# A change to a kernel

A Trainium2 kernel in raw Bass. Each change is traced through the code before it is run; then its result is given, and at the end why.

## The inputs

The reference program's inputs, by name, type and shape:

~~~text
x: float32 [128, 32, 512]
itok_B_1_14: int32 [128]
itok_B_0_15: int32 [128]
L0_cond_weight: float32 [16, 512, 512]
L0_attn_Wq: float32 [512, 512]
L0_attn_Wk: float32 [512, 128]
L0_attn_Wv: float32 [512, 128]
L0_attn_Wo: float32 [512, 512]
L0_cond2_weights: float32 [16, 32, 32]
L0_ffn_W_base: float32 [512, 512]
L0_ffn_b_base: float32 [512]
L0_ffn_W_gate: float32 [8, 512]
L0_ffn_A: float32 [8, 16, 512]
L0_ffn_B: float32 [8, 512, 16]
~~~

## The kernel

This version passes the check below. Parts that the changes do not touch are left out, as marked.

~~~python
from contextlib import ExitStack
import numpy as np
import concourse.bass as bass
from concourse import mybir
F32 = mybir.dt.float32
F32R = mybir.dt.float32r
BF16 = mybir.dt.bfloat16
I32 = mybir.dt.int32
U32 = mybir.dt.uint32
ALU = mybir.AluOpType
ACT = mybir.ActivationFunctionType
X = mybir.AxisListType.X
P = 128
NB, T, D = 128, 32, 512
KC = D // P
NA = 16
SPT = P // T
NT = NB // SPT
ST = (NB + NA * (SPT - 1)) // SPT
NSLOT = ST * SPT
KV, G, HD = 8, 4, 16
HALF = HD // 2
NQ, NKV = KV * G * HD, KV * HD
NQK = NQ + NKV
NQKV = NQ + 2 * NKV
E, R = 8, 16
ER = E * R
NF = D + ER + E
VW = HD + 1
XB = 4
NEG = -1.0e30
ROPE_BASE = 500000.0
# ... lines 33 to 60 left out
    at, where = 0, {}
# ... lines 62 to 65 left out
def build(nc, x, xt, ids_a, ids_m, wcond, wqkv, wo, wmix, wffn, wb, bias, consts, out, where):
    ncols = consts.shape[1]
    with ExitStack() as ctx:
        def sb(name, shape, dt=F32):
            return ctx.enter_context(nc.sbuf_tensor(name, shape, dt))
        def sem(name):
            return ctx.enter_context(nc.semaphore(name))
        ps = ctx.enter_context(nc.psum_tensor("ps", [P, 8, 512], F32))
        y_rows = nc.dram_tensor("y_rows", ((NB + NSLOT) * T, D), F32, kind="Internal").ap()
        cst = sb("cst", [P, ncols])
        def const(name):
            a, n = where[name]
            return cst[:, a:a + n]
        ident = const("ident")
        ident_bf = sb("ident_bf", [P, P], BF16)
        causal_bf = sb("causal_bf", [P, 2 * KV * T], BF16)
        wqkv_h = sb("wqkv_h", [P, KC, NQKV], F32R)
        wqkv_l = sb("wqkv_l", [P, KC, NQKV], F32R)
        mix_bd = sb("mix_bd", [P, NT, P])
        stage1 = ExitStack()
        def sb1(name, shape, dt=F32):
            return stage1.enter_context(nc.sbuf_tensor(name, shape, dt))
        w_all = sb1("w_all", [P, NA, KC, D])
        xt_raw = [sb1(f"xt_raw{u}", [P, SPT, KC, T]) for u in range(XB)]
        xt_sb = [sb1(f"xt_sb{p}", [P, KC, SPT, T]) for p in range(2)]
        y_sb = [sb1(f"y_sb{u}", [P, D]) for u in range(2)]
        wqkv_raw = sb1("wqkv_raw", [P, KC, NQKV])
        wide = sb1("wide", [P, ST * NA])
        ids_col = sb1("ids_col", [P, 1], I32)
        idsm_row = sb1("idsm_row", [1, NB], I32)
        idsf = sb1("idsf", [P, 1])
        onehot = sb1("onehot", [P, NA])
        tiles_a = sb1("tiles_a", [P, NA])
        end_a = sb1("end_a", [P, NA])
        base_a = sb1("base_a", [P, NA])
        pos_a = sb1("pos_a", [P, NA])
        pos = sb1("pos", [P, 1])
        match = sb1("match", [P, NSLOT])
        adapter_f = sb1("adapter_f", [P, ST])
        tile_adapter = sb1("tile_adapter", [P, ST], I32)
        slot_sample = sb1("slot_sample", [1, NSLOT], I32)
        pad = sb1("pad", [P, ST])
        y_row = sb1("y_row", [P, ST], U32)
        y_row_now = [sb1(f"y_row_now{p}", [P, 1], U32) for p in range(2)]
        stage1.close()
        y_nat = [sb(f"y_nat{p}", [P, D]) for p in range(2)]
        x_nat = [sb(f"x_nat{p}", [P, D]) for p in range(2)]
        yt_h = sb("yt_h", [P, KC, P], F32R)
        yt_l = sb("yt_l", [P, KC, P], F32R)
        rope_a = sb("rope_a", [P, NQK])
# ... lines 116 to 133 left out
        first = sb("first", [P, E])
# ... lines 135 to 148 left out
        bias_sb = sb("bias_sb", [P, D])
        cst_in = sem("cst_in")
        ids_in = sem("ids_in")
        w_in = [sem(f"w_in{a}") for a in range(NA)]
        wqkv_in = sem("wqkv_in")
        xt_in = [sem(f"xt_in{u}") for u in range(XB)]
        mix_in = sem("mix_in")
        w2_in = sem("w2_in")
        y_in = [sem(f"y_in{p}") for p in range(2)]
        x_in = [sem(f"x_in{p}") for p in range(2)]
        set_up = sem("set_up")
        route_ps = sem("route_ps")
        routed = sem("routed")
        w_ready = sem("w_ready")
        xt_ready = sem("xt_ready")
        y_ps = sem("y_ps")
        y_copied = sem("y_copied")
        y_stored = [sem(f"y_stored{u}") for u in range(2)]
        zeroed = sem("zeroed")
        y_row_ready = sem("y_row_ready")
        wqkv_hi = sem("wqkv_hi")
        wqkv_lo = sem("wqkv_lo")
        w2_hi = sem("w2_hi")
        w2_lo = sem("w2_lo")
        yt_ps, yt_hi, yt_lo = sem("yt_ps"), sem("yt_hi"), sem("yt_lo")
        qkv_ps, roped_parts, roped, v_ready = sem("qkv_ps"), sem("roped_parts"), sem("roped"), sem("v_ready")
# ... lines 175 to 183 left out
        out_ps, out_ready = sem("out_ps"), sem("out_ready")
        out_stored = [sem(f"out_stored{p}") for p in range(2)]
        RSTEPS = 12
        def need(eng, s, n):
            if not isinstance(n, int) or n > 0:
                eng.wait_ge(s, n)
        def has(t):
            return not isinstance(t, int) or 0 <= t < NT
        def pipelined(eng, iteration, ahead=1):
            for i in range(2):
                iteration(i, i % 2, i // 2)
            with eng.Fori(1, NT // 2 - ahead) as k:
                for u in range(2):
                    iteration(k * 2 + u, u, k)
            for i in range(NT - 2 * ahead, NT + 2):
                iteration(i, i % 2, i // 2)
        block = ctx.enter_context(nc.Block())
        @block.sync
        def _(sp):
            sp.dma_start(ids_col[:], ids_a.rearrange("(p a) -> p a", a=1)).then_inc(ids_in, 16)
            sp.dma_start(idsm_row[:], ids_m.rearrange("(a p) -> a p", a=1)).then_inc(ids_in, 16)
            sp.dma_start(cst[:], consts).then_inc(cst_in, 16)
            sp.wait_ge(routed, 1)
            def gather(i, u, again):
                regs = [sp.value_load(slot_sample[0:1, bass.ds((i * XB + u) * SPT + j, 1)], min_val=0, max_val=NB - 1)
                        for j in range(SPT)]
                for j in range(SPT):
                    if again and j == 0:
                        sp.wait_ge(xt_ready, i * XB + (u - XB + 1))
                    sp.dma_start(xt_raw[u][:, j].rearrange("p c t -> p (c t)"), xt[bass.ds(regs[j] * P, P), :]).then_inc(xt_in[u], 16)
            for u in range(XB):
                gather(0, u, False)
            with sp.Fori(1, ST // XB) as i:
                for u in range(XB):
                    gather(i, u, True)
            sp.wait_ge(y_ps, ST)
            sp.wait_ge(y_copied, ST)
            sp.wait_ge(mix_in, 16 * NB)
            sp.wait_ge(wqkv_lo, 1)
            for u in range(2):
                sp.wait_ge(y_stored[u], 16 * (ST // 2))
            def rows(t):
                return bass.ds(t * P, P)
            def load_y(t, p):
                if has(t):
                    need(sp, yt_ps, t - 1)
                    sp.dma_start(y_nat[p][:], y_rows[rows(t), :]).then_inc(y_in[p], 16)
            def load_x(t, p):
                if has(t):
                    need(sp, x2_ready, t - 1)
                    sp.dma_start(x_nat[p][:], x[rows(t), :]).then_inc(x_in[p], 16)
            load_y(0, 0)
            load_y(1, 1)
            load_x(0, 0)
            sp.dma_start(wo_raw[:], wo).then_inc(w2_in, 16)
            sp.dma_start(wf_raw[:], wffn).then_inc(w2_in, 16)
            sp.dma_start(wb_sb[:], wb).then_inc(w2_in, 16)
            sp.dma_start(bias_sb[:], bias.rearrange("(a d) -> a d", a=1).broadcast_to([P, D])).then_inc(w2_in, 16)
            load_y(2, 0)
            def iteration(i, p, k):
                load_y(i + 3, 1 - p)
                if has(i - 2):
                    sp.wait_ge(out_ready, i - 1)
                    sp.dma_start(out[rows(i - 2), :], o_sb[p][:]).then_inc(out_stored[p], 16)
                load_x(i + 1, 1 - p)
            pipelined(sp, iteration, ahead=2)
            for p in range(2):
                sp.wait_ge(out_stored[p], 16 * (NT // 2))
        @block.gpsimd
        def _(pool):
            pool.memset(mix_bd[:], 0.0).then_inc(zeroed, 1)
            def scatter(i, u, p):
                tile = i * XB + u
                pool.wait_ge(y_copied, tile + 1)
                pool.tensor_copy(y_row_now[p][:], y_row[:, bass.ds(tile, 1)]).then_inc(y_row_ready, 1)
                pool.wait_ge(y_row_ready, tile + 1)
                pool.wait_ge(routed, 2)
                pool.indirect_dma_start(y_rows[:, :], bass.IndirectOffsetOnAxis(ap=y_row_now[p][:, 0:1], axis=0),
                                        y_sb[p][:], None).then_inc(y_stored[p], 16)
            pool.wait_ge(cst_in, 16)
            pool.wait_ge(routed, 2)
            with pool.Fori(0, ST // XB) as i:
                for u in range(XB):
                    scatter(i, u, u % 2)
            pool.wait_ge(y_ps, ST)
            for u in range(2):
                pool.wait_ge(y_stored[u], 16 * (ST // 2))
            pool.wait_ge(mix_in, 16 * NB)
            pool.wait_ge(wqkv_lo, 1)
            for p in range(2):
                pool.memset(v_bd[p][:], 0.0).then_inc(zeroed, 1)
            pool.wait_ge(zeroed, 3)
            for p in range(2):
                pool.tensor_copy(v_bd[p][:, :, :, HD], const("own_sample").rearrange("p (h s) -> p h s", h=1)
                                 .broadcast_to([P, KV, SPT])).then_inc(zeroed, 1)
            def iteration(i, p, k):
                if has(i):
                    pool.wait_ge(roped_parts, i + 1)
                    need(pool, qkt_ps, i)
                    pool.tensor_tensor(qk[:], rope_a[:], rope_b[:], ALU.add).then_inc(roped, 1)
                if has(i - 1):
                    if isinstance(i, int) and i == 1:
                        pool.wait_ge(w2_in, 64)
                    pool.wait_ge(x2_ready, i)
                    need(pool, out_ready, i - 2)
                    pool.tensor_tensor(x2b[1 - p][:], x2[:], bias_sb[:], ALU.add).then_inc(x2b_ready, 1)
            pipelined(pool, iteration)
        @block.scalar
        def _(act):
            act.wait_ge(ids_in, 32)
            for a in range(NA):
                if a >= 3:
                    act.wait_ge(w_in[a - 3], 16)
                    act.sem_inc(w_ready, 1)
                act.dma_start(w_all[:, a], wcond[a]).then_inc(w_in[a], 16)
            act.dma_start(wqkv_raw[:], wqkv).then_inc(wqkv_in, 16)
            for a in range(NA - 3, NA):
                act.wait_ge(w_in[a], 16)
                act.sem_inc(w_ready, 1)
            act.wait_ge(zeroed, 1)
            with act.Fori(0, NT) as g:
                for j in range(SPT):
                    m = act.value_load(idsm_row[0:1, bass.ds(g * SPT + j, 1)], min_val=0, max_val=NA - 1)
                    q = slice(j * T, (j + 1) * T)
                    act.dma_start(mix_bd[q, bass.ds(g, 1), q], wmix[bass.ds(m * T, T), :]
                                  .rearrange("c (a d) -> c a d", a=1)).then_inc(mix_in, 16)
            act.wait_ge(wqkv_in, 16)
            act.activation(wqkv_h[:], wqkv_raw[:], ACT.Copy).then_inc(wqkv_hi, 1)
            act.wait_ge(y_ps, ST)
            for u in range(2):
                act.wait_ge(y_stored[u], 16 * (ST // 2))
            act.wait_ge(mix_in, 16 * NB)
            act.wait_ge(wqkv_lo, 1)
            def split_hi(t):
                if has(t):
                    act.wait_ge(yt_ps, t + 1)
                    need(act, qkv_ps, t)
                    act.activation(yt_h[:], ps[:, 0, :].rearrange("p (c n) -> p c n", c=KC), ACT.Copy).then_inc(yt_hi, 1)
            split_hi(0)
            def iteration(i, p, k):
                if has(i - 1):
                    act.wait_ge(shifted, i)
                    act.activation(prob[:], prob[:], ACT.Exp, scale=HD ** -0.5).then_inc(exp_ready, 1)
                if has(i):
                    act.wait_ge(roped_parts, i + 1)
                    if isinstance(i, int) and i == 0:
                        act.wait_ge(zeroed, 5)
                    need(act, cx_ps, i - 1)
                    for j in range(SPT):
                        q = slice(j * T, (j + 1) * T)
                        last = act.activation(v_bd[p][q, :, j, 0:HD],
                                              ps[q, 2, NKV:2 * NKV].rearrange("p (h d) -> p h d", h=KV), ACT.Copy)
                    last.then_inc(v_ready, 1)
                if has(i - 1):
                    act.wait_ge(pt_ps, i)
                    need(act, cx_ps, i - 1)
                    act.activation(pt[:, 0:KV // 2], ps[:, 3, :].rearrange("p (h n) -> p h n", h=KV // 2),
                                   ACT.Copy).then_inc(pt_lower, 1)
                split_hi(i + 1)
                if has(i - 2):
                    act.wait_ge(route_step, (i - 2) * RSTEPS + 7)
                    act.activation(rs[:, 4:5], rs[:, 0:1], ACT.Exp, bias=rs[:, 2:3], scale=-1.0).then_inc(gate_exp, 1)
                    act.wait_ge(hwt_ps, i - 1)
                    need(act, out_ps, i - 2)
                    act.activation(hwt[:], ps[:, 6, 0:P], ACT.Copy).then_inc(hwt_ready, 1)
                if has(i - 1):
                    act.wait_ge(cxt_ps, i)
                    need(act, wo_ps, i - 1)
                    act.activation(cxt_h[:].rearrange("p g s t -> p s g t"),
                                   ps[:, 0, :].rearrange("p (s g t) -> p s g t", s=SPT, g=G), ACT.Copy).then_inc(cxt_hi, 1)
                if has(i):
                    act.wait_ge(qkt_ps, i + 1)
                    need(act, scores_ps, i)
                    act.activation(qt[:].rearrange("p s (g t) -> p s g t", g=G),
                                   ps[:, 1, :].rearrange("p (g s t) -> p s g t", s=SPT, g=G), ACT.Copy).then_inc(qt_ready, 1)
                if isinstance(i, int) and i == 0:
                    act.wait_ge(w2_in, 64)
                    act.activation(wo_h[:], wo_raw[:], ACT.Copy)
                    act.activation(wf_h[:], wf_raw[:], ACT.Copy).then_inc(w2_hi, 1)
                if has(i - 1):
                    act.wait_ge(x3t_ps, i)
                    need(act, out_ps, i - 1)
                    act.activation(x3t_h[:], ps[:, 6, :].rearrange("p (c n) -> p c n", c=KC), ACT.Copy).then_inc(x3t_hi, 1)
            pipelined(act, iteration)
        @block.vector
        def _(dve):
            steps = [0]
            def then(ins):
                steps[0] += 1
                ins.then_inc(set_up, 1)
                dve.wait_ge(set_up, steps[0])
            dve.wait_ge(ids_in, 32)
            then(dve.tensor_copy(idsf[:], ids_col[:]))
            dve.wait_ge(cst_in, 16)
            then(dve.tensor_scalar(onehot[:], const("iota_a"), idsf[:, 0:1], None, ALU.is_equal))
            dve.tensor_copy(ident_bf[:], ident)
            dve.tensor_copy(causal_bf[:].rearrange("p (h t) -> p h t", t=T),
                            const("causal").rearrange("p (a t) -> p a t", a=1).broadcast_to([P, 2 * KV, T]))
            dve.wait_ge(route_ps, 1)
            wide_m = wide[:, 0:NA * NT].rearrange("p (a m) -> p a m", a=NA)
            count = ps[:, 0, NA:2 * NA].rearrange("p (a m) -> p a m", m=1).broadcast_to([P, NA, NT])
            four = const("four_m").rearrange("p (a m) -> p a m", a=1).broadcast_to([P, NA, NT])
            then(dve.tensor_tensor(wide_m, count, four, ALU.is_gt))
            then(dve.tensor_reduce(tiles_a[:], wide_m, X, ALU.add))
# ... lines 388 to 390 left out
                                   ALU.mult))
            then(dve.tensor_reduce(end_a[:], wide_a, X, ALU.add))
            then(dve.tensor_tensor(base_a[:], end_a[:], tiles_a[:], ALU.subtract))
            then(dve.scalar_tensor_tensor(pos_a[:], base_a[:], float(SPT), ps[:, 0, 0:NA], ALU.mult, ALU.add))
            then(dve.tensor_tensor(pos_a[:], pos_a[:], onehot[:], ALU.mult))
            then(dve.tensor_reduce(pos[:], pos_a[:], X, ALU.add))
            then(dve.tensor_scalar(match[:], const("iota_slot"), pos[:, 0:1], None, ALU.is_equal))
            MATCHED = steps[0]
            assert MATCHED == MATCH_STEP
            wide_t = wide[:, 0:ST * NA].rearrange("p (t a) -> p t a", a=NA)
            tile_no = const("iota_tile").rearrange("p (t a) -> p t a", a=1).broadcast_to([P, ST, NA])
            then(dve.tensor_tensor(wide_t, tile_no, end_a[:].rearrange("p (t a) -> p t a", t=1).broadcast_to([P, ST, NA]),
                                   ALU.is_ge))
            then(dve.tensor_reduce(adapter_f[:], wide_t, X, ALU.add))
            dve.tensor_scalar(tile_adapter[:], adapter_f[:], float(NA - 1), None, ALU.min)
            dve.wait_ge(route_ps, 2)
            dve.tensor_copy(slot_sample[:], ps[0:1, 1, 0:NSLOT]).then_inc(routed, 1)
            then(dve.tensor_scalar(pad[:], ps[:, 2, ST:2 * ST], -1.0, 1.0, ALU.mult, ALU.add))
            then(dve.tensor_tensor(pad[:], pad[:], const("pad_row"), ALU.mult))
            then(dve.tensor_tensor(pad[:], ps[:, 2, 0:ST], pad[:], ALU.add))
            dve.tensor_scalar(y_row[:], pad[:], const("token"), None, ALU.add).then_inc(routed, 1)
            def order_x(i, u, again):
                dve.wait_ge(xt_in[u], i * 64 + 64)
                if again or u >= 2:
                    dve.wait_ge(y_ps, i * XB + (u - 1))
                dve.tensor_copy(xt_sb[u % 2][:].rearrange("p c s t -> p s c t"), xt_raw[u][:]).then_inc(xt_ready, 1)
            def copy_y(i, u, again):
                dve.wait_ge(y_ps, i * XB + u + 1)
                if again or u >= 2:
                    dve.wait_ge(y_stored[u % 2], i * 32 + 16 * (u // 2))
                dve.tensor_copy(y_sb[u % 2][:], ps[:, 4 + u, :]).then_inc(y_copied, 1)
            order_x(0, 0, False)
            for u in range(XB):
                if u + 1 < XB:
                    order_x(0, u + 1, False)
                else:
                    order_x(1, 0, True)
                copy_y(0, u, False)
            with dve.Fori(1, ST // XB - 1) as i:
                for u in range(XB):
                    order_x(i if u + 1 < XB else i + 1, (u + 1) % XB, True)
                    copy_y(i, u, True)
            for u in range(XB):
                if u + 1 < XB:
                    order_x(ST // XB - 1, u + 1, True)
                copy_y(ST // XB - 1, u, True)
            dve.wait_ge(wqkv_hi, 1)
            dve.tensor_tensor(wqkv_l[:], wqkv_raw[:], wqkv_h[:].bitcast(F32), ALU.subtract).then_inc(wqkv_lo, 1)
            for u in range(2):
                dve.wait_ge(y_stored[u], 16 * (ST // 2))
            dve.wait_ge(mix_in, 16 * NB)
            dve.wait_ge(wqkv_lo, 1)
            def split_lo(t):
                if has(t):
                    dve.wait_ge(yt_hi, t + 1)
                    dve.tensor_tensor(yt_l[:], ps[:, 0, :].rearrange("p (c n) -> p c n", c=KC),
                                      yt_h[:].bitcast(F32), ALU.subtract).then_inc(yt_lo, 1)
            split_lo(0)
            cos = const("cos").rearrange("p (h d) -> p h d", h=1).broadcast_to([P, NQK // HD, HD])
# ... lines 450 to 459 left out
                def step(ins):
                    at[0] += 1
                    ins.then_inc(route_step, 1)
                    dve.wait_ge(route_step, t * RSTEPS + at[0])
# ... lines 464 to 486 left out
            def iteration(i, p, k):
# ... lines 488 to 525 left out
                if has(i - 2):
                    dve.wait_ge(out_ps, i - 1)
                    dve.wait_ge(x2b_ready, i - 1)
                    need(dve, out_stored[p], k * 16 - 16)
                    dve.tensor_tensor(o_sb[p][:], ps[:, 7, :], x2b[p][:], ALU.add).then_inc(out_ready, 1)
                if has(i):
                    dve.wait_ge(qkt_ps, i + 1)
# ... lines 533 to 535 left out
                    for s in range(SPT):
                        last = dve.tensor_tensor(k_bd[:, s], kt[:, s].broadcast_to([P, KV, T]), mask, ALU.mult)
                    last.then_inc(k_ready, 1)
                if isinstance(i, int) and i == 0:
                    dve.wait_ge(w2_hi, 1)
                    dve.tensor_tensor(wo_l[:], wo_raw[:], wo_h[:].bitcast(F32), ALU.subtract)
                    dve.tensor_tensor(wf_l[:], wf_raw[:], wf_h[:].bitcast(F32), ALU.subtract).then_inc(w2_lo, 1)
                if has(i - 1):
                    dve.wait_ge(wo_ps, i)
                    dve.wait_ge(x_in[1 - p], k * 16 + 16 * p)
                    need(dve, x3t_ps, i - 1)
                    need(dve, x2b_ready, i - 1)
                    dve.tensor_tensor(x2[:], ps[:, 5, :], x_nat[1 - p][:], ALU.add).then_inc(x2_ready, 1)
                    dve.wait_ge(x3t_hi, i)
                    dve.tensor_tensor(x3t_l[:], ps[:, 6, :].rearrange("p (c n) -> p c n", c=KC),
                                      x3t_h[:].bitcast(F32), ALU.subtract).then_inc(x3t_lo, 1)
            pipelined(dve, iteration)
        @block.tensor
        def _(pe):
            def product(out_ap, a_h, a_l, b_h, b_l, start, stop):
                pe.matmul(out_ap, a_h, b_h, start=start, stop=False)
                pe.matmul(out_ap, a_h, b_l, start=False, stop=False)
                return pe.matmul(out_ap, a_l, b_h, start=False, stop=stop)
            pe.wait_ge(set_up, 2)
            pe.matmul(ps[:, 0, 0:NA], const("before"), onehot[:], start=True, stop=True)
            pe.matmul(ps[:, 0, NA:2 * NA], const("ones"), onehot[:], start=True, stop=True).then_inc(route_ps, 1)
            pe.wait_ge(set_up, MATCH_STEP)
            slots = match[:].rearrange("p (t j) -> p t j", j=SPT)
            for j in range(SPT):
                q = slice(j * T, (j + 1) * T)
                pe.matmul(ps[q, 2, 0:ST], const("sample_row"), slots[:, :, j], start=True, stop=True)
                pe.matmul(ps[q, 2, ST:2 * ST], const("ones")[:, 0:T], slots[:, :, j], start=True, stop=True)
            pe.matmul(ps[0:1, 1, 0:NSLOT], const("sample"), match[:], start=True, stop=True).then_inc(route_ps, 1)
            def adapter_product(i, u, again):
                a = pe.value_load(tile_adapter[0:1, bass.ds(i * XB + u, 1)], min_val=0, max_val=NA - 1)
                pe.wait_ge(w_ready, a + 1)
                pe.wait_ge(xt_ready, i * XB + u + 1)
                if again:
                    pe.wait_ge(y_copied, i * XB + (u - XB + 1))
                for c in range(KC):
                    last = pe.matmul(ps[:, 4 + u, :], xt_sb[u % 2][:, c].rearrange("p s t -> p (s t)"),
                                     w_all[:, bass.ds(a, 1), c, :], start=(c == 0), stop=(c == KC - 1))
                last.then_inc(y_ps, 1)
            pe.wait_ge(routed, 1)
            for u in range(XB):
                adapter_product(0, u, False)
            with pe.Fori(1, ST // XB) as i:
                for u in range(XB):
                    adapter_product(i, u, True)
            pe.wait_ge(wqkv_lo, 1)
            pe.wait_ge(y_copied, ST)
            pe.wait_ge(mix_in, 16 * NB)
            def y_transpose(t, p, k):
                if has(t):
                    pe.wait_ge(y_in[p], k * 16 + 16)
                    need(pe, cxt_lo, t - 2)
                    for c in range(KC):
                        last = pe.transpose(ps[:, 0, c * P:(c + 1) * P], y_nat[p][:, c * P:(c + 1) * P], ident)
                    last.then_inc(yt_ps, 1)
            y_transpose(0, 0, 0)
            def scores(t, half):
                pe.matmul(ps[:, 3 + half, :], ident_bf[:], causal_bf[:], start=True, stop=False)
                for s in range(2 * half, 2 * half + 2):
                    n = (s % 2) * KV * T
                    last = pe.matmul(ps[:, 3 + half, n:n + KV * T], qt[:, s, :], k_bd[:, s].rearrange("p h t -> p (h t)"),
                                     start=False, stop=(s % 2 == 1))
                if half:
                    last.then_inc(scores_ps, 1)
            def iteration(i, p, k):
                if has(i):
# ... lines 606 to 608 left out
                    for c in range(KC):
                        a_h, a_l = yt_h[:, c, :], yt_l[:, c, :]
                        product(ps[:, 1, :], a_h, a_l, wqkv_h[:, c, 0:NQ], wqkv_l[:, c, 0:NQ], c == 0, c == KC - 1)
                        last = product(ps[:, 2, 0:2 * NKV], a_h, a_l, wqkv_h[:, c, NQ:NQKV], wqkv_l[:, c, NQ:NQKV],
                                       c == 0, c == KC - 1)
                    last.then_inc(qkv_ps, 1)
                if has(i - 2):
                    pe.wait_ge(x3t_lo, i - 1)
                    pe.wait_ge(x2_ready, i - 1)
                    for c in range(KC):
                        last = product(ps[:, 5, 0:ER + E], x3t_h[:, c, :], x3t_l[:, c, :], wf_h[:, c, D:NF], wf_l[:, c, D:NF],
                                       c == 0, c == KC - 1)
                    last.then_inc(h_ps, 1)
                if has(i - 1):
                    pe.wait_ge(exp_ready, i)
                    for h in range(KV):
                        n = (h % 4) * P
                        last = pe.transpose(ps[:, 3 + h // 4, n:n + P], prob[:, h].rearrange("p s t -> p (s t)"), ident)
                    last.then_inc(pt_ps, 1)
                y_transpose(i + 1, 1 - p, k + p if not isinstance(i, int) else (i + 1) // 2)
                if has(i - 2):
# ... lines 630 to 651 left out
                if has(i - 2):
                    pe.wait_ge(hwt_ready, i - 1)
                    pe.matmul(ps[:, 7, :], hwt[:], wb_sb[:], start=False, stop=True).then_inc(out_ps, 1)
                if has(i):
                    pe.wait_ge(roped, i + 1)
# ... lines 657 to 662 left out
                if has(i - 1):
                    pe.wait_ge(cxt_lo, i)
                    need(pe, hw_ready, i - 1)
                    for g in range(G):
                        last = product(ps[:, 5, :], cxt_h[:, g].rearrange("p s t -> p (s t)"),
                                       cxt_l[:, g].rearrange("p s t -> p (s t)"), wo_h[:, g, :], wo_l[:, g, :],
                                       g == 0, g == G - 1)
                    last.then_inc(wo_ps, 1)
                if has(i):
                    pe.wait_ge(qt_ready, i + 1)
# ... lines 673 to 675 left out
                if has(i - 1):
# ... lines 677 to 680 left out
                    for c in range(KC):
                        last = pe.matmul(ps[:, 6, c * P:(c + 1) * P], x2[:, c * P:(c + 1) * P], mix, start=True, stop=True)
                    last.then_inc(x3t_ps, 1)
                if has(i):
                    scores(i, 1)
            pipelined(pe, iteration)
MATCH_STEP = 11
def kernel(x, itok_B_1_14, itok_B_0_15, L0_cond_weight, L0_attn_Wq, L0_attn_Wk, L0_attn_Wv, L0_attn_Wo,
           L0_cond2_weights, L0_ffn_W_base, L0_ffn_b_base, L0_ffn_W_gate, L0_ffn_A, L0_ffn_B):
    import concourse.bacc as bacc
    from concourse.bass_utils import run_bass_kernel_spmd
    def chunked(w):
        return w.reshape(KC, P, w.shape[1]).transpose(1, 0, 2)
    a = np.asarray
    x = a(x)
    consts, where = constants()
    wq = a(L0_attn_Wq).reshape(D, KV, G, HD).transpose(0, 2, 1, 3).reshape(D, NQ)
    arrays = {
        "x": x.reshape(NB * T, D),
        "xt": x.reshape(NB, T, KC, P).transpose(0, 3, 2, 1).reshape(NB * P, KC * T),
        "ids_a": a(itok_B_1_14),
        "ids_m": a(itok_B_0_15),
        "wcond": a(L0_cond_weight).transpose(0, 2, 1).reshape(NA, KC, P, D).transpose(0, 2, 1, 3),
        "wqkv": chunked(np.concatenate([wq, a(L0_attn_Wk), a(L0_attn_Wv)], 1)),
        "wo": a(L0_attn_Wo).reshape(KV, G, HD, D).transpose(0, 2, 1, 3).reshape(P, G, D),
        "wmix": a(L0_cond2_weights).reshape(NA * T, T),
        "wffn": chunked(np.concatenate([a(L0_ffn_W_base).T, a(L0_ffn_A).reshape(ER, D).T, a(L0_ffn_W_gate).T], 1)),
        "wb": a(L0_ffn_B).transpose(0, 2, 1).reshape(ER, D),
        "bias": a(L0_ffn_b_base),
        "consts": consts,
    }
    arrays = {name: np.ascontiguousarray(v) for name, v in arrays.items()}
    nc = bacc.Bacc("TRN2", target_bir_lowering=False, num_devices=1)
    args = [nc.dram_tensor(name, v.shape, mybir.dt.from_np(v.dtype), kind="ExternalInput").ap()
            for name, v in arrays.items()]
    out = nc.dram_tensor("out", (NB * T, D), F32, kind="ExternalOutput").ap()
    build(nc, *args, out, where)
    result = run_bass_kernel_spmd(nc, [arrays], core_ids=[0])
    return result.results[0]["out"].reshape(NB, T, D)
~~~

## The check

Each version is built for the chip and then run in the instruction-level simulator with its race detector on. The run must end, and the outputs must be finite and agree with the reference within bounds. A version can fail by a data race, a semaphore race, a deadlock, NaN or inf, wrong values, a read of memory that it has not written, or a refusal by the build. The simulator fills memory that was never written with NaN and refuses most reads of bytes that still belong to an earlier tile.

## Change 1, to the kernel above

~~~diff
--- before.py
+++ after.py
@@ -78,7 +78,7 @@
             return cst[:, a:a + n]
         ident = const("ident")
         ident_bf = sb("ident_bf", [P, P], BF16)
-        causal_bf = sb("causal_bf", [P, 2 * KV * T], BF16)
+        causal_bf = sb("causal_bf", [P, T], BF16)
         wqkv_h = sb("wqkv_h", [P, KC, NQKV], F32R)
         wqkv_l = sb("wqkv_l", [P, KC, NQKV], F32R)
         mix_bd = sb("mix_bd", [P, NT, P])
@@ -90,7 +90,12 @@
         xt_sb = [sb1(f"xt_sb{p}", [P, KC, SPT, T]) for p in range(2)]
         y_sb = [sb1(f"y_sb{u}", [P, D]) for u in range(2)]
         wqkv_raw = sb1("wqkv_raw", [P, KC, NQKV])
-        wide = sb1("wide", [P, ST * NA])
+        wide = w_all[:, NA - 1].rearrange("p c n -> p (c n)")[:, 0:ST * NA]
+        mix_own = wqkv_raw[:].rearrange("p c n -> p (c n)")[:, 0:NT * T].rearrange("p (g d) -> p g d", d=T)
+        mix_sum = wqkv_raw[:].rearrange("p c n -> p (c n)")[:, NT * T:2 * NT * T].rearrange("p (g d) -> p g d", d=T)
+        wmix_sb = sb1("wmix_sb", [P, NA, T])
+        ids_mix = sb1("ids_mix", [P, NT])
+        idsm_f = sb1("idsm_f", [1, NB])
         ids_col = sb1("ids_col", [P, 1], I32)
         idsm_row = sb1("idsm_row", [1, NB], I32)
         idsf = sb1("idsf", [P, 1])
@@ -100,13 +105,12 @@
         base_a = sb1("base_a", [P, NA])
         pos_a = sb1("pos_a", [P, NA])
         pos = sb1("pos", [P, 1])
-        match = sb1("match", [P, NSLOT])
+        match = wide[:, 0:NSLOT]
         adapter_f = sb1("adapter_f", [P, ST])
         tile_adapter = sb1("tile_adapter", [P, ST], I32)
         slot_sample = sb1("slot_sample", [1, NSLOT], I32)
-        pad = sb1("pad", [P, ST])
+        pad = wide[:, NSLOT:NSLOT + ST]
         y_row = sb1("y_row", [P, ST], U32)
-        y_row_now = [sb1(f"y_row_now{p}", [P, 1], U32) for p in range(2)]
         stage1.close()
         y_nat = [sb(f"y_nat{p}", [P, D]) for p in range(2)]
         x_nat = [sb(f"x_nat{p}", [P, D]) for p in range(2)]
@@ -152,7 +156,10 @@
         w_in = [sem(f"w_in{a}") for a in range(NA)]
         wqkv_in = sem("wqkv_in")
         xt_in = [sem(f"xt_in{u}") for u in range(XB)]
-        mix_in = sem("mix_in")
+        wmix_in = sem("wmix_in")
+        mix_part = sem("mix_part")
+        mix_added = sem("mix_added")
+        mix_ready = sem("mix_ready")
         w2_in = sem("w2_in")
         y_in = [sem(f"y_in{p}") for p in range(2)]
         x_in = [sem(f"x_in{p}") for p in range(2)]
@@ -165,7 +172,6 @@
         y_copied = sem("y_copied")
         y_stored = [sem(f"y_stored{u}") for u in range(2)]
         zeroed = sem("zeroed")
-        y_row_ready = sem("y_row_ready")
         wqkv_hi = sem("wqkv_hi")
         wqkv_lo = sem("wqkv_lo")
         w2_hi = sem("w2_hi")
@@ -187,12 +193,14 @@
         def need(eng, s, n):
             if not isinstance(n, int) or n > 0:
                 eng.wait_ge(s, n)
+        def numbers(engine, ap, top):
+            return nc.values_load_multi_w_load_instructions(ap, engines=[engine], min_val=0, max_val=top)[1]
         def has(t):
             return not isinstance(t, int) or 0 <= t < NT
         def pipelined(eng, iteration, ahead=1):
-            for i in range(2):
+            for i in range(4):
                 iteration(i, i % 2, i // 2)
-            with eng.Fori(1, NT // 2 - ahead) as k:
+            with eng.Fori(2, NT // 2 - ahead) as k:
                 for u in range(2):
                     iteration(k * 2 + u, u, k)
             for i in range(NT - 2 * ahead, NT + 2):
@@ -203,10 +211,11 @@
             sp.dma_start(ids_col[:], ids_a.rearrange("(p a) -> p a", a=1)).then_inc(ids_in, 16)
             sp.dma_start(idsm_row[:], ids_m.rearrange("(a p) -> a p", a=1)).then_inc(ids_in, 16)
             sp.dma_start(cst[:], consts).then_inc(cst_in, 16)
+            for j in range(SPT):
+                sp.dma_start(wmix_sb[j * T:(j + 1) * T], wmix.rearrange("(a c) d -> c a d", a=NA)).then_inc(wmix_in, 16)
             sp.wait_ge(routed, 1)
             def gather(i, u, again):
-                regs = [sp.value_load(slot_sample[0:1, bass.ds((i * XB + u) * SPT + j, 1)], min_val=0, max_val=NB - 1)
-                        for j in range(SPT)]
+                regs = numbers(mybir.EngineType.SP, slot_sample[0:1, bass.ds((i * XB + u) * SPT, SPT)], NB - 1)
                 for j in range(SPT):
                     if again and j == 0:
                         sp.wait_ge(xt_ready, i * XB + (u - XB + 1))
@@ -218,7 +227,7 @@
                     gather(i, u, True)
             sp.wait_ge(y_ps, ST)
             sp.wait_ge(y_copied, ST)
-            sp.wait_ge(mix_in, 16 * NB)
+            sp.wait_ge(mix_ready, SPT)
             sp.wait_ge(wqkv_lo, 1)
             for u in range(2):
                 sp.wait_ge(y_stored[u], 16 * (ST // 2))
@@ -252,23 +261,30 @@
         @block.gpsimd
         def _(pool):
             pool.memset(mix_bd[:], 0.0).then_inc(zeroed, 1)
-            def scatter(i, u, p):
-                tile = i * XB + u
-                pool.wait_ge(y_copied, tile + 1)
-                pool.tensor_copy(y_row_now[p][:], y_row[:, bass.ds(tile, 1)]).then_inc(y_row_ready, 1)
-                pool.wait_ge(y_row_ready, tile + 1)
-                pool.wait_ge(routed, 2)
-                pool.indirect_dma_start(y_rows[:, :], bass.IndirectOffsetOnAxis(ap=y_row_now[p][:, 0:1], axis=0),
-                                        y_sb[p][:], None).then_inc(y_stored[p], 16)
-            pool.wait_ge(cst_in, 16)
+            def store_y(t):
+                pool.wait_ge(y_copied, t + 1)
+                pool.indirect_dma_start(y_rows[:, :], bass.IndirectOffsetOnAxis(ap=y_row[:, t:t + 1], axis=0),
+                                        y_sb[t % 2][:], None).then_inc(y_stored[t % 2], 16)
             pool.wait_ge(routed, 2)
-            with pool.Fori(0, ST // XB) as i:
-                for u in range(XB):
-                    scatter(i, u, u % 2)
+            for t in range(ST):
+                store_y(t)
+                if t == MIX_FROM:
+                    pool.wait_ge(wqkv_lo, 1)
+                    pool.memset(mix_sum, 0.0).then_inc(mix_added, 1)
+                if t > MIX_FROM and (t - MIX_FROM) % 2 == 0 and (t - MIX_FROM) // 2 <= NA:
+                    n = (t - MIX_FROM) // 2
+                    pool.wait_ge(mix_part, n)
+                    pool.wait_ge(mix_added, n)
+                    pool.tensor_tensor(mix_sum, mix_sum, mix_own, ALU.add).then_inc(mix_added, 1)
+            pool.wait_ge(mix_added, NA + 1)
+            for j in range(SPT):
+                q = slice(j * T, (j + 1) * T)
+                pool.tensor_copy(mix_bd[q, :, q], mix_sum[q]).then_inc(mix_ready, 1)
+                pool.wait_ge(mix_ready, j + 1)
             pool.wait_ge(y_ps, ST)
             for u in range(2):
                 pool.wait_ge(y_stored[u], 16 * (ST // 2))
-            pool.wait_ge(mix_in, 16 * NB)
+            pool.wait_ge(mix_ready, SPT)
             pool.wait_ge(wqkv_lo, 1)
             for p in range(2):
                 pool.memset(v_bd[p][:], 0.0).then_inc(zeroed, 1)
@@ -290,29 +306,24 @@
             pipelined(pool, iteration)
         @block.scalar
         def _(act):
-            act.wait_ge(ids_in, 32)
-            for a in range(NA):
-                if a >= 3:
-                    act.wait_ge(w_in[a - 3], 16)
-                    act.sem_inc(w_ready, 1)
+            for a in range(3):
                 act.dma_start(w_all[:, a], wcond[a]).then_inc(w_in[a], 16)
             act.dma_start(wqkv_raw[:], wqkv).then_inc(wqkv_in, 16)
-            for a in range(NA - 3, NA):
+            for a in range(NA):
                 act.wait_ge(w_in[a], 16)
                 act.sem_inc(w_ready, 1)
-            act.wait_ge(zeroed, 1)
-            with act.Fori(0, NT) as g:
-                for j in range(SPT):
-                    m = act.value_load(idsm_row[0:1, bass.ds(g * SPT + j, 1)], min_val=0, max_val=NA - 1)
-                    q = slice(j * T, (j + 1) * T)
-                    act.dma_start(mix_bd[q, bass.ds(g, 1), q], wmix[bass.ds(m * T, T), :]
-                                  .rearrange("c (a d) -> c a d", a=1)).then_inc(mix_in, 16)
-            act.wait_ge(wqkv_in, 16)
-            act.activation(wqkv_h[:], wqkv_raw[:], ACT.Copy).then_inc(wqkv_hi, 1)
+                if a + 3 == NA - 1:
+                    act.wait_ge(route_ps, 4)
+                    act.wait_ge(routed, 2)
+                if a + 3 < NA:
+                    act.dma_start(w_all[:, a + 3], wcond[a + 3]).then_inc(w_in[a + 3], 16)
+                if a == 3:
+                    act.wait_ge(wqkv_in, 16)
+                    act.activation(wqkv_h[:], wqkv_raw[:], ACT.Copy).then_inc(wqkv_hi, 1)
             act.wait_ge(y_ps, ST)
             for u in range(2):
                 act.wait_ge(y_stored[u], 16 * (ST // 2))
-            act.wait_ge(mix_in, 16 * NB)
+            act.wait_ge(mix_ready, SPT)
             act.wait_ge(wqkv_lo, 1)
             def split_hi(t):
                 if has(t):
@@ -373,12 +384,12 @@
                 ins.then_inc(set_up, 1)
                 dve.wait_ge(set_up, steps[0])
             dve.wait_ge(ids_in, 32)
+            dve.tensor_copy(idsm_f[:], idsm_row[:])
             then(dve.tensor_copy(idsf[:], ids_col[:]))
             dve.wait_ge(cst_in, 16)
             then(dve.tensor_scalar(onehot[:], const("iota_a"), idsf[:, 0:1], None, ALU.is_equal))
             dve.tensor_copy(ident_bf[:], ident)
-            dve.tensor_copy(causal_bf[:].rearrange("p (h t) -> p h t", t=T),
-                            const("causal").rearrange("p (a t) -> p a t", a=1).broadcast_to([P, 2 * KV, T]))
+            dve.tensor_copy(causal_bf[:], const("causal"))
             dve.wait_ge(route_ps, 1)
             wide_m = wide[:, 0:NA * NT].rearrange("p (a m) -> p a m", a=NA)
             count = ps[:, 0, NA:2 * NA].rearrange("p (a m) -> p a m", m=1).broadcast_to([P, NA, NT])
@@ -394,21 +405,23 @@
             then(dve.scalar_tensor_tensor(pos_a[:], base_a[:], float(SPT), ps[:, 0, 0:NA], ALU.mult, ALU.add))
             then(dve.tensor_tensor(pos_a[:], pos_a[:], onehot[:], ALU.mult))
             then(dve.tensor_reduce(pos[:], pos_a[:], X, ALU.add))
-            then(dve.tensor_scalar(match[:], const("iota_slot"), pos[:, 0:1], None, ALU.is_equal))
-            MATCHED = steps[0]
-            assert MATCHED == MATCH_STEP
             wide_t = wide[:, 0:ST * NA].rearrange("p (t a) -> p t a", a=NA)
             tile_no = const("iota_tile").rearrange("p (t a) -> p t a", a=1).broadcast_to([P, ST, NA])
             then(dve.tensor_tensor(wide_t, tile_no, end_a[:].rearrange("p (t a) -> p t a", t=1).broadcast_to([P, ST, NA]),
                                    ALU.is_ge))
             then(dve.tensor_reduce(adapter_f[:], wide_t, X, ALU.add))
             dve.tensor_scalar(tile_adapter[:], adapter_f[:], float(NA - 1), None, ALU.min)
+            then(dve.tensor_scalar(match, const("iota_slot"), pos[:, 0:1], None, ALU.is_equal))
+            assert steps[0] == MATCH_STEP
             dve.wait_ge(route_ps, 2)
             dve.tensor_copy(slot_sample[:], ps[0:1, 1, 0:NSLOT]).then_inc(routed, 1)
-            then(dve.tensor_scalar(pad[:], ps[:, 2, ST:2 * ST], -1.0, 1.0, ALU.mult, ALU.add))
-            then(dve.tensor_tensor(pad[:], pad[:], const("pad_row"), ALU.mult))
-            then(dve.tensor_tensor(pad[:], ps[:, 2, 0:ST], pad[:], ALU.add))
-            dve.tensor_scalar(y_row[:], pad[:], const("token"), None, ALU.add).then_inc(routed, 1)
+            dve.wait_ge(route_ps, 3)
+            then(dve.tensor_scalar(pad, ps[:, 2, ST:2 * ST], -1.0, 1.0, ALU.mult, ALU.add))
+            then(dve.tensor_tensor(pad, pad, const("pad_row"), ALU.mult))
+            then(dve.tensor_tensor(pad, ps[:, 2, 0:ST], pad, ALU.add))
+            dve.tensor_scalar(y_row[:], pad, const("token"), None, ALU.add).then_inc(routed, 1)
+            dve.wait_ge(route_ps, 4)
+            then(dve.tensor_copy(ids_mix[:], ps[:, 3, 0:NT]))
             def order_x(i, u, again):
                 dve.wait_ge(xt_in[u], i * 64 + 64)
                 if again or u >= 2:
@@ -419,6 +432,13 @@
                 if again or u >= 2:
                     dve.wait_ge(y_stored[u % 2], i * 32 + 16 * (u // 2))
                 dve.tensor_copy(y_sb[u % 2][:], ps[:, 4 + u, :]).then_inc(y_copied, 1)
+            def mix_share(a, first=False):
+                if not first:
+                    dve.wait_ge(mix_added, a + 1)
+                dve.scalar_tensor_tensor(
+                    mix_own, ids_mix[:].rearrange("p (g d) -> p g d", d=1).broadcast_to([P, NT, T]),
+                    const("iota_a")[:, bass.ds(a, 1)],
+                    wmix_sb[:, bass.ds(a, 1), :].broadcast_to([P, NT, T]), ALU.is_equal, ALU.mult).then_inc(mix_part, 1)
             order_x(0, 0, False)
             for u in range(XB):
                 if u + 1 < XB:
@@ -426,19 +446,27 @@
                 else:
                     order_x(1, 0, True)
                 copy_y(0, u, False)
-            with dve.Fori(1, ST // XB - 1) as i:
+            dve.wait_ge(wqkv_hi, 1)
+            dve.tensor_tensor(wqkv_l[:], wqkv_raw[:], wqkv_h[:].bitcast(F32), ALU.subtract).then_inc(wqkv_lo, 1)
+            dve.wait_ge(wmix_in, 16 * SPT)
+            dve.wait_ge(wqkv_lo, 1)
+            def slot_tiles(i, with_mix):
                 for u in range(XB):
                     order_x(i if u + 1 < XB else i + 1, (u + 1) % XB, True)
                     copy_y(i, u, True)
+                    if with_mix and u % 2 == 0:
+                        mix_share(i * 2 + (u // 2 - 2))
+            with dve.Fori(1, 1 + NA // 2) as i:
+                slot_tiles(i, True)
+            for i in range(1 + NA // 2, ST // XB - 1):
+                slot_tiles(i, False)
             for u in range(XB):
                 if u + 1 < XB:
                     order_x(ST // XB - 1, u + 1, True)
                 copy_y(ST // XB - 1, u, True)
-            dve.wait_ge(wqkv_hi, 1)
-            dve.tensor_tensor(wqkv_l[:], wqkv_raw[:], wqkv_h[:].bitcast(F32), ALU.subtract).then_inc(wqkv_lo, 1)
             for u in range(2):
                 dve.wait_ge(y_stored[u], 16 * (ST // 2))
-            dve.wait_ge(mix_in, 16 * NB)
+            dve.wait_ge(mix_ready, SPT)
             dve.wait_ge(wqkv_lo, 1)
             def split_lo(t):
                 if has(t):
@@ -560,14 +588,19 @@
             pe.matmul(ps[:, 0, 0:NA], const("before"), onehot[:], start=True, stop=True)
             pe.matmul(ps[:, 0, NA:2 * NA], const("ones"), onehot[:], start=True, stop=True).then_inc(route_ps, 1)
             pe.wait_ge(set_up, MATCH_STEP)
-            slots = match[:].rearrange("p (t j) -> p t j", j=SPT)
+            pe.matmul(ps[0:1, 1, 0:NSLOT], const("sample"), match, start=True, stop=True).then_inc(route_ps, 1)
             for j in range(SPT):
                 q = slice(j * T, (j + 1) * T)
-                pe.matmul(ps[q, 2, 0:ST], const("sample_row"), slots[:, :, j], start=True, stop=True)
-                pe.matmul(ps[q, 2, ST:2 * ST], const("ones")[:, 0:T], slots[:, :, j], start=True, stop=True)
-            pe.matmul(ps[0:1, 1, 0:NSLOT], const("sample"), match[:], start=True, stop=True).then_inc(route_ps, 1)
-            def adapter_product(i, u, again):
-                a = pe.value_load(tile_adapter[0:1, bass.ds(i * XB + u, 1)], min_val=0, max_val=NA - 1)
+                pe.matmul(ps[q, 2, 0:ST], const("sample_row"), match[:, j:NSLOT:SPT], start=True, stop=True)
+                last = pe.matmul(ps[q, 2, ST:2 * ST], const("ones")[:, 0:T], match[:, j:NSLOT:SPT], start=True, stop=True)
+            last.then_inc(route_ps, 1)
+            for j in range(SPT):
+                last = pe.matmul(ps[j * T:(j + 1) * T, 3, 0:NT], const("ones")[0:1, 0:T], idsm_f[0:1, j:NB:SPT],
+                                 start=True, stop=True)
+            last.then_inc(route_ps, 1)
+            def adapters(i):
+                return numbers(mybir.EngineType.PE, tile_adapter[0:1, bass.ds(i * XB, XB)], NA - 1)
+            def adapter_product(i, u, a, again):
                 pe.wait_ge(w_ready, a + 1)
                 pe.wait_ge(xt_ready, i * XB + u + 1)
                 if again:
@@ -577,14 +610,14 @@
                                      w_all[:, bass.ds(a, 1), c, :], start=(c == 0), stop=(c == KC - 1))
                 last.then_inc(y_ps, 1)
             pe.wait_ge(routed, 1)
-            for u in range(XB):
-                adapter_product(0, u, False)
+            for u, a in enumerate(adapters(0)):
+                adapter_product(0, u, a, False)
             with pe.Fori(1, ST // XB) as i:
-                for u in range(XB):
-                    adapter_product(i, u, True)
+                for u, a in enumerate(adapters(i)):
+                    adapter_product(i, u, a, True)
             pe.wait_ge(wqkv_lo, 1)
             pe.wait_ge(y_copied, ST)
-            pe.wait_ge(mix_in, 16 * NB)
+            pe.wait_ge(mix_ready, SPT)
             def y_transpose(t, p, k):
                 if has(t):
                     pe.wait_ge(y_in[p], k * 16 + 16)
@@ -593,8 +626,9 @@
                         last = pe.transpose(ps[:, 0, c * P:(c + 1) * P], y_nat[p][:, c * P:(c + 1) * P], ident)
                     last.then_inc(yt_ps, 1)
             y_transpose(0, 0, 0)
+            causal = causal_bf[:].rearrange("p (h t) -> p h t", h=1).broadcast_to([P, 2 * KV, T])
             def scores(t, half):
-                pe.matmul(ps[:, 3 + half, :], ident_bf[:], causal_bf[:], start=True, stop=False)
+                pe.matmul(ps[:, 3 + half, :], ident_bf[:], causal, start=True, stop=False)
                 for s in range(2 * half, 2 * half + 2):
                     n = (s % 2) * KV * T
                     last = pe.matmul(ps[:, 3 + half, n:n + KV * T], qt[:, s, :], k_bd[:, s].rearrange("p h t -> p (h t)"),
@@ -684,7 +718,8 @@
                 if has(i):
                     scores(i, 1)
             pipelined(pe, iteration)
-MATCH_STEP = 11
+MATCH_STEP = 13
+MIX_FROM = 2
 def kernel(x, itok_B_1_14, itok_B_0_15, L0_cond_weight, L0_attn_Wq, L0_attn_Wk, L0_attn_Wv, L0_attn_Wo,
            L0_cond2_weights, L0_ffn_W_base, L0_ffn_b_base, L0_ffn_W_gate, L0_ffn_A, L0_ffn_B):
     import concourse.bacc as bacc
~~~

### Trace

1. Hunks in order.
 - `causal_bf` becomes [P,32].
 - `wide` is now w_all[:,15] columns 0:704, with `match` at 0:176 and `pad` at 176:220.
 - `mix_own` and `mix_sum` are wqkv_raw floats 0:1024 and 1024:2048. `wmix_sb`, `ids_mix` and `idsm_f` are new; `y_row_now` is gone.
 - `mix_in` and `y_row_ready` are replaced by wmix_in, mix_part, mix_added, mix_ready.
 - `numbers` loads several registers. `pipelined` peels four iterations.
 - SP loads wmix four times. Pool's stores are unrolled, with 16 additions and four copies into mix_bd.
 - ACT's weight loads are reordered, and the mix DMAs and its ids_in and zeroed waits are dropped. Pool's cst_in wait is dropped.
 - DVE moves match to after adapter_f, adds `ids_mix` and `mix_share`, and moves the wqkv_l subtraction.
 - PE reorders the route matmuls, writes bank 3, and reads a broadcast `causal`. MATCH_STEP is 13.

2. Sizes: ST = 176//4 = 44, NSLOT = 176, NT = 32, ST//XB = 11. w_all[:,15] holds 2048 floats, so 704 fit. wqkv_raw holds 4*768 = 3072, so 2048 fit. Stage 1 gains 2048+128+512 bytes and loses 2816+704+176+8; no space question remains.

3. Step count. Old: idsf 1, onehot 2, wide_m 3, tiles_a 4, one left-out `then` 5, end_a 6, base_a 7, pos_a 8 and 9, pos 10, match 11. The passing assert confirms it. New: wide_t 11, adapter_f 12, match 13. The assert holds. `match` overwrites wide_t's first 176 columns only after the wait on set_up 12, when the reduce is complete.

4. Can the DMA of wcond[15] overwrite live scratch? ACT issues it at a=12, after `act.wait_ge(route_ps, 4)` and `act.wait_ge(routed, 2)`. PE's last read of match precedes route_ps 3. DVE's last read of pad is the y_row instruction, which gives routed 2. Both are covered. Readers of adapter 15 wait for w_ready 16, which follows w_in[15]. Neither of ACT's waits depends on a product, so even a tile 0 that uses adapter 15 cannot form a cycle.

5. Route PSUM. PE writes bank 1 (route_ps 2), bank 2 (3), bank 3 (4). DVE reads bank 1 after 2, bank 2 after 3, bank 3 after 4, so PE is always on a later bank; products then use 4 to 7. The Trainium skill's PSUM page makes collisions a matter of bank and quadrant, and none is shared here. Each matmul group is a single start=True write, so no partial sum is cleared.

6. New bank 3 operands: lhsT `const("ones")[0:1, 0:T]` is [1,32] and rhs `idsm_f[0:1, j:NB:SPT]` is [1,32], giving 32 partitions from 0/32/64/96. Value: ids_mix[j*32+c, g] = idsm[4g+j], small integers exact in fp32. idsm_f is written by DVE's first copy, before the idsf copy on the same FIFO engine whose completion gives set_up 1, and PE waits for set_up 13.

7. wqkv_raw reuse. ACT reads it at a=3 after wqkv_in, giving wqkv_hi. DVE waits for that, subtracts, increments wqkv_lo and waits for it before any mix_share. Pool's memset of mix_sum waits wqkv_lo 1. All raw reads precede both writers.

8. Does Pool's stop at t=2 block DVE? Before wqkv_lo, DVE copies tiles 0 to 3. Tile 2 needs y_stored[0] >= 16 (tile 0) and tile 3 needs y_stored[1] >= 16 (tile 1). Both stores are issued before Pool waits. order_x(1,0) needs y_ps 3 and xt_in[0] 128; SP's gather needs xt_ready 1. No cycle forms.

9. Mix handshake, first trip i=1. After copying tile 4 (y_stored[0] >= 32, tiles 0 and 2), mix_share(0) waits mix_added 1 from the memset and gives mix_part 1. Pool at t=4 stores tile 4, waits mix_part 1 and mix_added 1, adds, and reaches 2. Tile 5 needs tiles 1 and 3 stored, issued earlier. Tile 6 needs y_stored[0] >= 48, tile 4 included, and mix_share(1) waits mix_added 2.
 - Middle, i=4: a=6 and 7 at tiles 16 and 18. Pool's n is 7 and 8 at the same tiles.
 - Last, i=8: a=14 and 15 at tiles 32 and 34. Pool's n=16 at t=34, and t=36 is excluded. mix_added ends at 17 = NA+1.
 The wait on a+1 also protects mix_own from being rewritten while Pool reads it.

10. mix_share values: p=j*32+c selects wmix_sb[p,a,d] = wmix[a*32+c,d] where ids_mix equals a. Sixteen one-hot shares sum to the block that the old DMA copied. wmix_in reaches 64 through four DMAs and the wait is for the full 64. All operands start at partition 0, so the Vector page's cross-quadrant hang does not arise. The scalar `const("iota_a")[:, bass.ds(a, 1)]` is a [P,1] fp32 pointer at a register offset, a legal size and dtype; whether the builder accepts a register address there is shown by no line.

11. mix_bd: the early memset and the final copies are both Pool instructions. The Trainium skill's GPSIMD page warns that another core's partitions may be stale between Pool instructions. Here each partition stays with its own core, and Pool waits on mix_added 17, signalled by later Pool work. The copies use quadrant slices with matching [32,32,32] shapes. mix_ready reaches 4, and every former mix_in wait is now for 4.

12. Stage 1 memory is reused by y_nat and others. SP, ACT, PE, DVE and Pool all wait mix_ready 4, which follows every read of wmix_sb, ids_mix, mix_own and mix_sum. y_row's offset reads end by y_stored 16*22 on each parity, which the engines that write the new tensors await. PE's read of idsm_f precedes y_ps 44.

13. Removed waits: Pool's const reads come after routed 2, itself after DVE's cst_in wait. ACT no longer reads ids or writes mix_bd. y_row is read directly by a static column after routed 2, so no staging copy is needed.

14. `pipelined`: ahead=1 covers 0-3, 4-29, 30-33; ahead=2 covers 0-3, 4-27, 28-33. At i=3 DVE waits x_in[0] >= 32, which is tile 2. DVE's slot loop covers 0, 1-8, 9, 10, with order_x one tile ahead.

15. Causal: the rhs [P,16,32] with zero step streams 512 columns into one bank, the same values as the old replicated tile. The register lists load four entries, 4i to 4i+3, at most 43, after routed 1.

16. Parts of constants, iteration and routing are left out and stay unjudged. The riskiest new access is the wcond[15] DMA over match and pad; `act.wait_ge(route_ps, 4)` with `act.wait_ge(routed, 2)` closes it. What remains is builder acceptance of the dynamic scalar and the multi-load. The forecast is a pass.

Verdict before the run: it passes the check (chance of passing: 85 in 100).

### Result

The version failed with a data race.

~~~text
RaceCondition: Serialization hazard (Pool instruction with Q7 core 2 reading SBUF partitions 32-47 then Pool instruction with Q7 core 0 reading SBUF partitions 32-47): the earlier instruction completes at semaphore $139 >= 352 and engine Pool has only waited for $139 >= 336 when the current instruction issues; two Q7 cores both reading, or both writing, the same 16 SBUF partitions at the same time can corrupt data and hang the Pool engine (seen on trn2 hardware). Make the Pool engine wait for the earlier instruction's completion before it issues the current one.
Earlier instruction:
I-979 :  PL DMACopy out=[dt.float32@y_rows_set:[[512, 9728], [1, 512]]] in=[dt.float32@y_sb0_set:[[512, 128], [1, 512]], dt.uint32@y_row_set+42:[[44, 128], [1, 1]], R[Pool_last_index_977]] queue=qPoolDynamic mode=Copy oob_is_err=True cce_op=AluOpType.bypass single_packet=False ant_dge_precooked=False  update:S[y_stored0]+=16
Current instruction:
I-987 :  PL TensorCopy wait:S[mix_ready]>=1 out=[dt.float32@mix_bd_set+131104:[[4096, 32], [128, 32], [1, 32]]] in=[dt.float32@wqkv_raw_set+99328:[[3072, 32], [1, 1024]]]  update:S[mix_ready]++1
~~~

## Trying a fix

The message pairs tile 42's indirect store, `y_row` offset 42 from `y_sb0`, with the j=1 copy into `mix_bd`, whose wait is `mix_ready` >= 1. The store completes `y_stored[0]` at 16*22 = 352. Pool is known past only 336: `y_copied` 43 follows DVE's wait for i*32 + 16*(u//2) = 10*32 + 16. The change's `mix_sum[q]` slices start at partition 32 for j=1, and cores count from there: core 0 reads partitions 32-47, which core 2 may still read for the store. Step 11 wrongly keeps each partition with its core. Tile 43's store and j=2, 3 are exposed alike. Pool's `y_stored` waits must precede the copies. The early `mix_bd` memset has the same core shift for writes; `zeroed` 1 names its completion directly.

~~~diff
--- before.py
+++ after.py
@@ -278,4 +278,7 @@
                     pool.tensor_tensor(mix_sum, mix_sum, mix_own, ALU.add).then_inc(mix_added, 1)
             pool.wait_ge(mix_added, NA + 1)
+            pool.wait_ge(zeroed, 1)
+            for u in range(2):
+                pool.wait_ge(y_stored[u], 16 * (ST // 2))
             for j in range(SPT):
                 q = slice(j * T, (j + 1) * T)
@@ -283,6 +286,4 @@
                 pool.wait_ge(mix_ready, j + 1)
             pool.wait_ge(y_ps, ST)
-            for u in range(2):
-                pool.wait_ge(y_stored[u], 16 * (ST // 2))
             pool.wait_ge(mix_ready, SPT)
             pool.wait_ge(wqkv_lo, 1)
~~~

Both parities reach 352 before any shifted copy issues, so no store's Q7 read remains open. The memset is complete too, and `mix_ready` already separates the copies. All 44 stores are issued before these waits and need nothing from `mix_ready`, so no cycle forms. Later `zeroed` increments follow the new wait on Pool. No memory is added. The remaining risk is a fault in the second phase, including left-out lines, that the first stop hid. Chance of passing: 88 in 100.

The patched version passed the check.

The run confirms that Pool's waits for 352 on both parities, placed before the copies, remove the race; the patched version was not run on a chip. It is a cure that keeps the change. "Pool's `y_stored` waits must precede the copies" is too strict: the j=0 copy starts at partition 0, so they could stand after it, and its overlap with the last stores is given up. No run tested `pool.wait_ge(zeroed, 1)` alone; the wait for `mix_added` 17 already follows later Pool work on all cores.

## Why change 1 failed

The deciding rule is that a Pool compute instruction counts its Q7 cores from its operand's start partition, and two cores must not both read, or both write, the same 16 partitions at once. It comes from the message, which says trn2 hardware showed corruption and hangs, so a chip is at risk too. The Trainium skill's GPSIMD page agrees that Pool instructions are no barrier between cores. Before the change ACT's DMAs filled `mix_bd`, and Pool's `v_bd` memsets started at partition 0, after both `y_stored` waits.

The trace in hindsight. Step 11 took the 16k map, which holds for a start at 0, and applied it to `q = slice(j * T, (j + 1) * T)`, whose starts are 32, 64 and 96 for j = 1 to 3. It also compared the copies only with the early memset and the additions, never with the stores just before them.

Steps 8, 9 and 12 counted `y_stored` correctly but asked only about cycles, buffer reuse and memory reuse. The printed order shows the gap: the loop ends in `store_y(43)`, the copies follow, and the waits for 16*22 come after them. The patched version moves those waits in front.

Step 16 ranked the wcond[15] DMA as riskiest; the message gives no fault there. Step 15 gave one range for both register lists: 4i to 4i+3, at most 43, fits only PE's `tile_adapter` list, while SP's `gather` loads `slot_sample` entries from (i*XB+u)*SPT, at most 175, which is still inside NSLOT = 176; this slip played no part in the failure.

To carry over. When Pool instructions on shared partitions start at different partitions, recount for each which Q7 core serves each 16 partitions. Where the core differs and both read, or both write, those partitions, check that Pool's waits cover the full completion of the earlier instruction, indirect DMAs included, before the later one issues.
